# A change to a kernel

A Trainium2 kernel in raw Bass. Each change is traced through the code before it is run; then its result is given, and at the end why.

## The inputs

The reference program's inputs, by name, type and shape:

~~~text
L0_attn_a_x: float32 [16, 512, 128]
L0_attn_a_W_in: float32 [128, 512]
L0_attn_a_conv_w: float32 [4, 1, 256]
L0_attn_a_conv_b: float32 [256]
L0_attn_a_W_x: float32 [256, 96]
L0_attn_a_W_dt: float32 [64, 256]
L0_attn_a_b_dt: float32 [256]
L0_attn_a_A_log: float32 [256, 16]
L0_attn_a_D: float32 [256]
L0_attn_a_W_out: float32 [256, 128]
L0_attn_b_Wq: float32 [256, 128]
L0_attn_b_Wk: float32 [256, 128]
L0_attn_b_Wv: float32 [512, 128]
L0_attn_b_Wa: float32 [8, 128]
L0_attn_b_A_log: float32 [8]
L0_attn_b_dt_bias: float32 [8]
L0_attn_b_q_conv_w: float32 [256, 1, 4]
L0_attn_b_k_conv_w: float32 [256, 1, 4]
L0_attn_b_v_conv_w: float32 [512, 1, 4]
L0_attn_b_Wg: float32 [512, 128]
L0_attn_b_Wo: float32 [128, 512]
L0_attn_b_o_norm_w: float32 [64]
L0_ffn_gamma1: float32 [128]
L0_ffn_Wq: float32 [128, 128]
L0_ffn_bq: float32 [128]
L0_ffn_Wdown: float32 [128, 64]
L0_ffn_bdown: float32 [64]
L0_ffn_Wup: float32 [64, 256]
L0_ffn_bup: float32 [256]
L0_ffn_Wo: float32 [128, 128]
L0_ffn_bo: float32 [128]
L0_ffn_gamma2: float32 [128]
L0_ffn_Wg: float32 [128, 8]
L0_ffn_bg: float32 [8]
L0_ffn_We: float32 [8, 128, 128]
~~~

## The kernel

This version passes the check below. Parts that the changes do not touch are left out, as marked.

~~~python
import concourse.bass as bass
from concourse import mybir
from contextlib import ExitStack, contextmanager
F32 = mybir.dt.float32
BF16 = mybir.dt.bfloat16
ALU = mybir.AluOpType
ACT = mybir.ActivationFunctionType
AXX = mybir.AxisListType.X
P = 128
B = 16
T = 512
DM = 128
# ... lines 13 to 18 left out
TAPS = 4
PAD = TAPS - 1
FH = 16
HD = DM // FH
LAT = 64
EX = 8
RMS_EPS = 1e-6
RH = 8
RN = 32
RV = 64
HH = 2
J = RH // HH
# ... lines 31 to 33 left out
PCH = 32
# ... lines 35 to 39 left out
        self.i, self.c, self.slot = i, c, c % 2
    def index(self):
        return self.i * 2 + self.c
    def count(self, per=1, k=None):
        return self.i * (2 * per) + self.c * per + (per if k is None else k)
# ... lines 45 to 49 left out
    def __init__(self, eng, sem, per=0):
        self.eng, self.sem, self.per, self.i, self.n = eng, sem, per, 0, 0
# ... lines 52 to 60 left out
    def sb(name, shape, dt=F32):
        return ctx.enter_context(nc.sbuf_tensor(tag + name, shape, dt))
    def sem(name):
        return nc.alloc_semaphore(tag + name)
# ... lines 65 to 69 left out
def bc(ap, *shape):
    return ap.broadcast_to(list(shape))
# ... lines 72 to 76 left out
        last = nc.vector.bn_stats(stats[:, tb, :], src[:, tb, :])
# ... lines 78 to 80 left out
        last = nc.vector.bn_aggr(mv[:, tb, :], stats[:, tb, :])
# ... lines 82 to 86 left out
        last = nc.vector.tensor_scalar(dst[:, tb, :], src[:, tb, :], mv[:, tb, 0:1], rstd[:, tb:tb + 1],
                                       ALU.subtract, ALU.mult)
# ... lines 89 to 99 left out
    last = Batch(0, B - 1)
# ... lines 101 to 117 left out
def state_space(nc, x_in, x_out, w):
# ... lines 119 to 123 left out
    with layer_scope(nc) as ctx:
        sb, sem = alloc(nc, ctx)
# ... lines 126 to 154 left out
        ps = ctx.enter_context(nc.psum_tensor("ss_ps", [P, 8, 512], F32))
        weights_in, ident_ready, taps_ready = sem("ss_weights_in"), sem("ss_ident_ready"), sem("ss_taps_ready")
        a_exp, pool_step, pre_step = sem("ss_a_exp"), sem("ss_pool_step"), sem("ss_pre_step")
        x_loaded = [sem("ss_x_loaded0"), sem("ss_x_loaded1")]
        xc_ready, z_ready, zT_ps, zT_ready = sem("ss_xc_ready"), sem("ss_z_ready"), sem("ss_zT_ps"), sem("ss_zT_ready")
# ... lines 160 to 163 left out
        dt_ps, u_ready, abs_ready, dte_ready, ln_ready = sem("ss_dt_ps"), sem("ss_u_ready"), sem("ss_abs_ready"), sem("ss_dte_ready"), sem("ss_ln_ready")
# ... lines 165 to 168 left out
        NW = 9
# ... lines 170 to 222 left out
        def _(act):
# ... lines 224 to 226 left out
            def decays(mid, n):
                if n == 0:
                    act.wait_ge(dt_ready, mid.count())
                for ct in range(CT):
                    k = n * CT + ct
                    ring_wait(act, scan_done, mid, NK, k - RA + 1)
                    act.activation(dA[:, k % RA, :], dt[:, mid.slot, ct, :], ACT.Exp,
                                   scale=a_neg[:, ct, n:n + 1]).then_inc(dA_ready, 1)
# ... lines 235 to 280 left out
        def _(dve):
# ... lines 282 to 308 left out
            def finish(post, n):
# ... lines 310 to 317 left out
                if n == 15:
# ... lines 319 to 321 left out
                    nc.vector.tensor_tensor(xn[:, :, :], xc[:, post.slot, :, :],
                                            ps[:, EVEN, :].rearrange("p (n d) -> p n d", n=NT), ALU.add).then_inc(xn_ready, 1)
            def statistics(pre):
# ... lines 325 to 328 left out
                nc.vector.tensor_scalar(var[:, :], mv[:, :, 1], LN_EPS, None, ALU.add).then_inc(var_ready, 1)
            def prepare(pre, n):
                link = pre_link
                if n == 0:
                    dve.wait_ge(rstd_ready, pre.count())
                    normalise(nc, xt[:, pre.slot, :, :], z, mv, rstd).then_inc(z_ready, 1)
                if n == 6:
                    for ct in range(CT):
                        dve.wait_ge(h_sig, pre.count(CT, ct + 1))
                        nc.vector.scalar_tensor_tensor(out=h[:, pre.slot, ct, :], in0=ps[:, EVEN + ct, :], scalar=conv_b[:, ct:ct + 1],
                                                       in1=sig[:, ct, :], op0=ALU.add, op1=ALU.mult).then_inc(h_ready, 1)
                if n == 8:
                    for ct in range(CT):
                        dve.wait_ge(gate_sig, pre.count(CT, ct + 1))
                        nc.vector.tensor_tensor(gate[:, pre.slot, ct, :], sig[:, ct, :], ps[:, EVEN + ct, :],
                                                ALU.mult).then_inc(gate_ready, 1)
# ... lines 345 to 353 left out
                if n == 13:
                    dve.wait_ge(u_ready, pre.count(CT))
                    nc.vector.scalar_tensor_tensor(out=e[:, :, :], in0=u[:, :, :], scalar=-1.0, in1=u[:, :, :],
                                                   op0=ALU.mult, op1=ALU.max).then_inc(abs_ready, 1)
                if n == 15:
                    dve.wait_ge(ln_ready, pre.count())
                    nc.vector.scalar_tensor_tensor(out=dt[:, pre.slot, :, :], in0=u[:, :, :], scalar=0.0, in1=e[:, :, :],
                                                   op0=ALU.max, op1=ALU.add).then_inc(dt_ready, 1)
                    dve.wait_ge(dt_ready, pre.count())
                    dve.wait_ge(h_ready, pre.count(CT))
                    nc.vector.tensor_tensor(dth[:, pre.slot, :, :], dt[:, pre.slot, :, :], h[:, pre.slot, :, :], ALU.mult).then_inc(dth_ready, 1)
# ... lines 365 to 377 left out
        def _(pe):
            pe.wait_ge(ident_ready, 1)
            pe.wait_ge(taps_ready, 1)
            pe.wait_ge(weights_in, NW * 16)
# ... lines 382 to 402 left out
            def finish(post, pre, n):
                if n < LEFT:
                    add_state(post, ST - LEFT + n)
                if n == 14:
                    pe.wait_ge(yT_ready, post.count())
                    if pre:
                        pe.wait_ge(u_ready, pre.count(CT))
# ... lines 410 to 419 left out
            def prepare(mid, pre, n):
                if n == 1:
                    pe.wait_ge(z_ready, pre.count())
                    if mid:
                        pe.wait_ge(u_ready, mid.count(CT))
# ... lines 425 to 436 left out
                if n == 7:
                    for ct in range(CT):
                        pe.wait_ge(h_ready, pre.count(CT, ct + 1))
                        nc.tensor.matmul(ps[:, EVEN + ct, :], w_in[:, CH + ct * P:CH + (ct + 1) * P],
                                         zT[:, PAD:PAD + T], start=True, stop=True).then_inc(gate_ps, 1)
# ... lines 442 to 472 left out
def feed_forward(nc, tag, x_in, x_out, w):
# ... lines 474 to 476 left out
    with layer_scope(nc) as ctx:
        sb, sem = alloc(nc, ctx, tag)
        ident = sb("ident", [P, P])
        wq, wdown = sb("wq", [P, DM]), sb("wdown", [P, LAT])
# ... lines 481 to 500 left out
        ps = ctx.enter_context(nc.psum_tensor(tag + "ps", [P, 8, 512], F32))
        weights_in, pool_step, consts_ready, turned_ready = sem("weights_in"), sem("pool_step"), sem("consts_ready"), sem("turned_ready")
        pre_step, mid_step, post_step = sem("pre_step"), sem("mid_step"), sem("post_step")
        x_loaded = [sem("x_loaded0"), sem("x_loaded1")]
        xc_ready, var_ready, rstd_ready, z_ready = sem("xc_ready"), sem("var_ready"), sem("rstd_ready"), sem("z_ready")
# ... lines 506 to 518 left out
        NW = len(loads)
# ... lines 520 to 524 left out
        def _(sp):
# ... lines 526 to 530 left out
            def slot_free(n):
                sp.wait_ge(z_ready, n.count())
# ... lines 533 to 536 left out
            for dst, src in loads:
                sp.dma_start(dst, src).then_inc(weights_in, 16)
            batch_traffic(sp, load, store, slot_free)
            sp.wait_ge(stored, B * 16 + 16)
        @block.gpsimd
        def _(pool):
# ... lines 543 to 548 left out
            pool.memset(minus_half[:, :], -0.5).then_inc(consts_ready, 1)
            pool.wait_ge(consts_ready, 1)
            pool.wait_ge(weights_in, NW * 16)
            def values(n, tb):
# ... lines 553 to 557 left out
                pool.tensor_tensor(pv[:, tb % 2, :, :].rearrange("p (h d) g -> p h d g", d=HD),
                                   bc(s[:, tb, :, :].unsqueeze(2), P, FH, HD, FH),
                                   bc(by_dim(v[:, n.slot, tb, :]).unsqueeze(1), P, FH, HD, FH),
                                   ALU.mult).then_inc(pv_ready, 1)
            def body(post, mid, pre):
# ... lines 563 to 575 left out
                if pre:
                    pool.wait_ge(z_ready, pre.count())
                    pool.tensor_tensor(zb[:, pre.slot, :, :], z[:, :, :], bc(bo[:, :].unsqueeze(1), P, NT, DM),
                                       ALU.add).then_inc(zb_ready, 1)
                if mid:
                    values(mid, 2)
                if post:
                    pool.wait_ge(xc_ready, post.count())
                    pool.tensor_tensor(xr[:, :, :], x1[:, :, :], xc[:, post.slot, :, :], ALU.add).then_inc(xr_ready, 1)
# ... lines 585 to 588 left out
        def _(act):
            act.wait_ge(weights_in, NW * 16)
            def exponentials(n, tb):
                act.wait_ge(s_ready, n.count(NT, tb + 1))
                act.activation(s[:, tb, :, :], s[:, tb, :, :], ACT.Exp, scale=SCALE).then_inc(p_ready, 1)
# ... lines 594 to 604 left out
            def body(post, mid, pre):
                if post:
                    act.wait_ge(attnT_ps, post.count())
                    act.activation(attnT[:, :], ps[:, TURN, :], ACT.Copy).then_inc(attnT_ready, 1)
# ... lines 609 to 614 left out
                if post:
                    act.wait_ge(h2T_ps, post.count())
                    act.activation(h2T[:, :], ps[:, TURN, :], ACT.Copy, scale=g2[:, :]).then_inc(h2T_ready, 1)
# ... lines 618 to 621 left out
                if pre:
                    act.wait_ge(z_ready, pre.count())
# ... lines 624 to 628 left out
                    act.activation(hT[:, :], ps[:, KV0, :], ACT.Copy, scale=g1[:, :]).then_inc(hT_ready, 1)
# ... lines 630 to 640 left out
                if pre:
                    act.wait_ge(kv_ps, pre.count())
                    for a, dst in enumerate((kk[:, :, :], v[:, pre.slot, :, :])):
                        act.activation(dst, ps[:, KV0:KV0 + 2, :].rearrange("p b (m a x) -> p (b m) a x", a=2, x=DM)[:, :, a, :],
                                       ACT.Copy).then_inc(qkv_ready, 1)
                if post:
                    mixture(post, 2)
                if pre:
# ... lines 649 to 651 left out
                    act.activation(xc[:, pre.slot, :, :], xt[:, pre.slot, :, :], ACT.Copy).then_inc(xc_ready, 1)
# ... lines 653 to 656 left out
        def _(dve):
            dve.wait_ge(weights_in, NW * 16)
# ... lines 659 to 665 left out
            def statistics(n):
# ... lines 667 to 669 left out
                nc.vector.tensor_scalar(var[:, :], mv[:, :, 1], LN_EPS, None, ALU.add).then_inc(var_ready, 1)
            def normalised(n, mid):
# ... lines 672 to 676 left out
                normalise(nc, xt[:, n.slot, :, :], z, mv, rstd).then_inc(z_ready, 1)
                link(nc.vector.tensor_tensor(ms[:, :], rstd[:, :], rstd[:, :], ALU.mult))
                link(nc.vector.tensor_tensor(ms[:, :], ms[:, :], mv[:, :, 1], ALU.mult))
                nc.vector.tensor_scalar(ms[:, :], ms[:, :], RMS_EPS, None, ALU.add).then_inc(ms_ready, 1)
            def scores(n, tb):
# ... lines 682 to 687 left out
                nc.vector.tensor_tensor(qk[:, tb % 2, :, :].rearrange("p d (h g) -> p d h g", g=FH),
                                        bc(by_dim(ps[:, QB, tb * P:(tb + 1) * P]).unsqueeze(3), P, HD, FH, FH),
                                        bc(by_dim(kk[:, tb, :]).unsqueeze(2), P, HD, FH, FH),
                                        ALU.mult).then_inc(qk_ready, 1)
# ... lines 692 to 697 left out
            def weighted(n, tb):
# ... lines 699 to 702 left out
                nc.vector.tensor_reduce(out=attn[:, tb, :], in_=pv[:, tb % 2, :, :],
                                        op=ALU.add, axis=AXX).then_inc(o_done, 1)
                if tb == NT - 1:
                    dve.wait_ge(o_done, n.count(NT))
                    nc.vector.tensor_tensor(attn[:, :, :].rearrange("p n (h d) -> p (n h) d", d=HD),
                                            attn[:, :, :].rearrange("p n (h d) -> p (n h) d", d=HD),
                                            bc(tot[:, :, :].rearrange("p n h -> p (n h)").unsqueeze(2), P, NT * FH, HD),
                                            ALU.mult).then_inc(attn_ready, 1)
                    mid_link.end()
            def attended(n):
# ... lines 713 to 721 left out
                nc.vector.tensor_scalar(ms2[:, :], ms2[:, :], RMS_EPS, None, ALU.add).then_inc(ms2_ready, 1)
# ... lines 723 to 729 left out
            def gates(n):
# ... lines 731 to 733 left out
                nc.vector.tensor_tensor(lg[:, :, :], lg[:, :, :], bc(gsum[:, :].unsqueeze(2), P, NT, EX),
                                        ALU.mult).then_inc(gates_ready, 1)
            def experts(n, tb):
                dve.wait_ge(mixed, n.count(2 * NT, 2 * tb + 2))
                nc.vector.tensor_reduce(out=comb[:, tb, :], in_=mix[:, tb % 2, :, :],
                                        op=ALU.add, axis=AXX).then_inc(summed, 1)
                if tb == NT - 1:
# ... lines 741 to 743 left out
                    nc.vector.tensor_tensor(xn[:, :, :], xr[:, :, :], comb[:, :, :], ALU.add).then_inc(xn_ready, 1)
# ... lines 745 to 784 left out
        def _(pe):
            pe.wait_ge(weights_in, NW * 16)
            pe.wait_ge(consts_ready, 1)
# ... lines 788 to 807 left out
            def body(post, mid, pre):
# ... lines 809 to 843 left out
                if pre:
                    nc.tensor.matmul(ps[:, QB, :].rearrange("p (n d) -> p n d", n=NT), first[:, :],
                                     bc(b_q[:, :].unsqueeze(1), P, NT, DM), start=True, stop=False, skip_group_check=True)
                    for tb in range(NT):
                        last = nc.tensor.matmul(ps[:, QB, tb * P:(tb + 1) * P], hT[:, tb * P:(tb + 1) * P], wq[:, :],
# ... lines 849 to 860 left out
def normalised_columns(nc, x_in, zt_d):
    with layer_scope(nc) as ctx:
        sb, sem = alloc(nc, ctx)
        ident, minus_half = sb("nz_ident", [P, P]), sb("nz_minus_half", [P, NT])
        xt, z, zT = sb("nz_xt", [P, 2, NT, DM]), sb("nz_z", [P, NT, DM]), sb("nz_zT", [P, 2, PAD + T])
        stats, mv = sb("nz_stats", [P, NT + 1, 6]), sb("nz_mv", [P, NT, 2])
        var, rstd = sb("nz_var", [P, NT]), sb("nz_rstd", [P, NT])
        ps = ctx.enter_context(nc.psum_tensor("nz_ps", [P, 2, 512], F32))
        pool_step, consts_ready, dve_step = sem("nz_pool_step"), sem("nz_consts_ready"), sem("nz_dve_step")
        x_loaded = [sem("nz_x_loaded0"), sem("nz_x_loaded1")]
        stored = [sem("nz_stored0"), sem("nz_stored1")]
        var_ready, rstd_ready, z_ready = sem("nz_var_ready"), sem("nz_rstd_ready"), sem("nz_z_ready")
# ... lines 873 to 875 left out
        def _(sp):
            for a in range(2):
                sp.dma_start(xt[:, a, :, :], rows(x_in, a)).then_inc(x_loaded[a], 16)
            with sp.Fori(0, B // 2 - 1) as i:
                for a in range(2):
                    sp.wait_ge(z_ready, i * 2 + a + 1)
                    sp.dma_start(xt[:, a, :, :], rows(x_in, i * 2 + 2 + a)).then_inc(x_loaded[a], 16)
        @block.gpsimd
        def _(pool):
# ... lines 885 to 887 left out
            link(pool.memset(zT[:, :, 0:PAD], 0.0))
            pool.memset(minus_half[:, :], -0.5).then_inc(consts_ready, 1)
            pool.wait_ge(consts_ready, 1)
            with pool.Fori(0, B) as i:
# ... lines 892 to 894 left out
        def _(dve):
            link = Chain(dve, dve_step, 4)
            with dve.Fori(0, B // 2) as i:
                link.round(i)
                for a in range(2):
                    dve.wait_ge(x_loaded[a], i * 16 + 16)
                    norm_statistics(nc, link, xt[:, a, :, :], stats, mv)
                    nc.vector.tensor_scalar(var[:, :], mv[:, :, 1], LN_EPS, None, ALU.add).then_inc(var_ready, 1)
                    dve.wait_ge(rstd_ready, i * 2 + a + 1)
                    dve.wait_ge(zT_ps, i * 2 + a + 1)
                    normalise(nc, xt[:, a, :, :], z, mv, rstd).then_inc(z_ready, 1)
                link.end()
        @block.tensor
        def _(pe):
            pe.sem_inc(zT_ps, 1)
            pe.wait_ge(consts_ready, 1)
            with pe.Fori(0, B // 2) as i:
                for a in range(2):
                    pe.wait_ge(z_ready, i * 2 + a + 1)
# ... lines 914 to 918 left out
        def _(act):
# ... lines 920 to 922 left out
            act.wait_ge(consts_ready, 1)
            with act.Fori(0, B // 2) as i:
                for a in range(2):
                    act.wait_ge(zT_ps, i * 2 + a + 2)
                    act.wait_ge(stored[a], i * 16 + 16)
                    act.activation(zT[:, a, PAD:PAD + T], ps[:, 0, :], ACT.Copy).then_inc(zT_ready, 1)
                    act.wait_ge(zT_ready, i * 2 + a + 2)
                    act.dma_start(zt_d[:, i * 2 + a, :], zT[:, a, :]).then_inc(stored[a], 16)
            for a in range(2):
                act.wait_ge(stored[a], B // 2 * 16 + 16)
def projections(nc, zt_d, k_d, q_d, d_d, v_d, w):
    NP = T // PCH
    assert NP == B
    KD, VD = RH * RN, RH * RV
    VT = P // B
    NV = PCH // VT
    REP = RN // J
    V0, D0, SS = 4, 6, 6
# ... lines 941 to 947 stand in the diff
        zb = sb("pr_zb", [P, B, PAD + PCH])
        zc = sb("pr_zc", [P, 2, (PAD + PCH) * B])
        sg = sb("pr_sg", [P, 4, 512])
        act_kq = sb("pr_act_kq", [P, 4, 512])
        sq = sb("pr_sq", [P, 4, 512])
        root, inv = sb("pr_root", [P, 512]), sb("pr_inv", [P, 512])
        kq = sb("pr_kq", [P, 2, 2, HH, B, TCH])
        du, de = sb("pr_du", [P, HH, 512]), sb("pr_de", [P, HH, 512])
        dec = sb("pr_dec", [P, 2, HH, B, TCH])
        vv, vs = sb("pr_vv", [P, NV, VD]), sb("pr_vs", [P, 2, VD])
        rest, parts = sb("pr_rest", [P, NV, VD]), sb("pr_parts", [P, PARTS, NV, VD], BF16)
        ps = ctx.enter_context(nc.psum_tensor("pr_ps", [P, 8, 512], F32))
# ... lines 960 to 978 stand in the diff
            def body(post, mid, pre):
                if pre:
                    if mid:
                        sp.wait_ge(z_ready, mid.count())
                    sp.dma_start(zb[:, :, :], zt_d[:, :, bass.ds(pre.index() * PCH, PAD + PCH)]).then_inc(z_in, 16)
                if mid:
                    sp.wait_ge(lo_ready, mid.count(NV))
                    for part in range(PARTS):
                        for m in range(NV):
                            for h in range(HH):
                                sp.dma_start(v_d[part * HH + h, bass.ds(mid.index() * PCH + m * VT, VT)].rearrange("t (b j) v -> (t b) (j v)", j=J),
                                             parts[:, part, m, h * J * RV:(h + 1) * J * RV]).then_inc(v_stored, 16)
                    sp.wait_ge(kq_ready, mid.count(4))
                    for c in range(2):
                        for a, dst in enumerate((q_d, k_d)):
                            sp.dma_start(dst[mid.index() * 2 + c], kq[:, a, c, :, :, :].rearrange("p h b t -> p (h b t)")).then_inc(kq_stored, 16)
# ... lines 995 to 1001 left out
            for dst in (k_d, q_d, d_d):
                sp.dma_start(dst[2 * NP:2 * NP + 3], dst[0:3]).then_inc(d_stored, 16)
            sp.dma_start(v_d[:, T:T + PCH], v_d[:, 0:PCH]).then_inc(v_stored, 16)
            sp.wait_ge(d_stored, (NP * 2 + 3) * 16)
            sp.wait_ge(v_stored, (NP * PARTS * NV * HH + 1) * 16)
        @block.gpsimd
        def _(pool):
            link = Chain(pool, pool_step)
            link(pool.memset(head_sum[:, :, :], 1.0))
            link(pool.affine_select(out=head_sum[:, :, :], in_=head_sum[:, :, :], compare_op=ALU.is_ge, fill=0.0, base=0,
                                    pattern=[[-RN, J], [0, REP]], channel_multiplier=1))
            link(pool.affine_select(out=head_sum[:, :, :], in_=head_sum[:, :, :], compare_op=ALU.is_ge, fill=0.0, base=RN - 1,
                                    pattern=[[RN, J], [0, REP]], channel_multiplier=-1))
# ... lines 1015 to 1020 stand in the diff
                    pool.wait_ge(hi_ready, mid.count(NV, m + 1))
                    pool.tensor_tensor(rest[:, m, :], vv[:, m, :], parts[:, 0, m, :], ALU.subtract).then_inc(rest_ready, 1)
                    pool.wait_ge(mid_ready, mid.count(NV, m + 1))
                    pool.tensor_tensor(parts[:, 2, m, :], rest[:, m, :], parts[:, 1, m, :], ALU.subtract).then_inc(lo_ready, 1)
            pipelined(pool, body)
        @block.scalar
        def _(act):
            act.wait_ge(weights_in, NW * 16)
            act.activation(a_exp[:, :], a_log[:, :], ACT.Exp).then_inc(a_ready, 1)
            def value_sigmoid(n, m):
                act.wait_ge(v_ps, n.count(NV, m + 1))
                if m >= 2:
                    act.wait_ge(v_ready, n.count(NV, m - 1))
                act.activation(vs[:, m % 2, :], ps[:, V0 + m % 2, :], ACT.Sigmoid).then_inc(v_sig, 1)
            def upper_parts(n, m):
                act.wait_ge(v_ready, n.count(NV, m + 1))
                act.activation(parts[:, 0, m, :], vv[:, m, :], ACT.Copy).then_inc(hi_ready, 1)
                act.wait_ge(rest_ready, n.count(NV, m + 1))
# ... lines 1039 to 1045 stand in the diff
                    act.activation(sq[:, :, :], act_kq[:, :, :], ACT.Square).then_inc(kq_sq, 1)
                    value_sigmoid(mid, 1)
                    if post:
                        act.wait_ge(v_stored, post.count(PARTS * NV * HH * 16))
                    upper_parts(mid, 0)
                if pre:
                    act.wait_ge(z_in, pre.count(16))
                    act.activation(zc[:, pre.slot, :].rearrange("p (t b) -> p b t", b=B), zb[:, :, :], ACT.Copy).then_inc(z_ready, 1)
                if mid:
                    act.wait_ge(ss_ps, mid.count())
# ... lines 1056 to 1061 stand in the diff
                    act.activation(de[:, :, :], de[:, :, :], ACT.Exp, scale=-1.0).then_inc(de_ready, 1)
                    act.wait_ge(de_ready, mid.count())
                    act.activation(de[:, :, :], de[:, :, :], ACT.Ln, bias=1.0).then_inc(ln_ready, 1)
                    upper_parts(mid, 3)
                    act.wait_ge(dl_ready, mid.count())
                    if post:
                        act.wait_ge(d_stored, post.count(2 * 16))
                    for h in range(HH):
                        last = act.activation(dec[:, :, h, :, :].rearrange("p c b t -> p c t b"),
                                              du[:, h, :].rearrange("p (c t b) -> p c t b", b=B, c=2), ACT.Exp,
                                              scale=-1.0)
                    last.then_inc(d_ready, 1)
            pipelined(act, body)
# ... lines 1075 to 1082 stand in the diff
            def values(n, m):
                dve.wait_ge(v_sig, n.count(NV, m + 1))
                nc.vector.tensor_tensor(vv[:, m, :], vs[:, m % 2, :], ps[:, V0 + m % 2, :], ALU.mult).then_inc(v_ready, 1)
            def body(post, mid, pre):
                if mid:
                    link.round(mid)
                    dve.wait_ge(kq_sig, mid.count())
                    nc.vector.tensor_tensor(act_kq[:, :, :], sg[:, :, :], ps[:, 0:4, :], ALU.mult).then_inc(kq_silu, 1)
                    dve.wait_ge(d_ps, mid.count())
                    if post:
                        dve.wait_ge(d_ready, post.count())
                    for h in range(HH):
                        last = nc.vector.tensor_scalar(du[:, h, :], ps[:, D0 + h, :], dt_b[:, h:h + 1], None, ALU.add)
                    link(last)
                    nc.vector.scalar_tensor_tensor(out=de[:, :, :], in0=du[:, :, :], scalar=-1.0, in1=du[:, :, :],
                                                   op0=ALU.mult, op1=ALU.max).then_inc(du_ready, 1)
                    if post:
                        dve.wait_ge(lo_ready, post.count(NV))
                    values(mid, 0)
                    values(mid, 1)
                    dve.wait_ge(root_ready, mid.count())
                    link(nc.vector.tensor_scalar(inv[:, :], root[:, :], 1e-6, None, ALU.add))
# ... lines 1105 to 1110 stand in the diff
                        for h in range(HH):
                            n = a * HH + h
                            dve.wait_ge(inv_ps, mid.count(4, n + 1))
                            nc.vector.tensor_tensor(kq[:, a, :, h, :, :].rearrange("p c b t -> p c t b"),
                                                    act_kq[:, n, :].rearrange("p (c t b) -> p c t b", b=B, c=2),
                                                    ps[:, SS + (n + 1) % 2, :].rearrange("p (c t b) -> p c t b", b=B, c=2),
                                                    ALU.mult).then_inc(kq_ready, 1)
                    dve.wait_ge(ln_ready, mid.count())
                    link(nc.vector.scalar_tensor_tensor(out=du[:, :, :], in0=du[:, :, :], scalar=0.0, in1=de[:, :, :],
                                                        op0=ALU.max, op1=ALU.add))
                    for h in range(HH):
                        last = nc.vector.tensor_scalar(du[:, h, :], du[:, h, :], a_exp[:, h:h + 1], None, ALU.mult)
# ... lines 1123 to 1126 left out
        def _(pe):
            pe.wait_ge(taps_ready, 1)
            pe.wait_ge(consts_ready, 1)
            pe.wait_ge(weights_in, NW * 16)
            def values(n, m):
                if m >= 2:
                    pe.wait_ge(v_ready, n.count(NV, m - 1))
                for tap in range(TAPS):
                    last = nc.tensor.matmul(ps[:, V0 + m % 2, :], zc[:, n.slot, (tap + VT * m) * B:(tap + VT * (m + 1)) * B],
                                            cv[:, tap, :], start=(tap == 0), stop=(tap == TAPS - 1))
# ... lines 1137 to 1149 stand in the diff
                        last = nc.tensor.matmul(ps[:, D0 + h, :], wa_rep[:, h, :, :].rearrange("p j n -> p (j n)"),
                                                zc[:, mid.slot, PAD * B:(PAD + PCH) * B], start=True, stop=True)
                    last.then_inc(d_ps, 1)
                    values(mid, 0)
                    values(mid, 1)
                    pe.wait_ge(kq_sq, mid.count())
                    pe.wait_ge(du_ready, mid.count())
                    for n in range(4):
                        last = nc.tensor.matmul(ps[RN * n:RN * (n + 1), SS, :], head_sum[:, :, :].rearrange("p j r -> p (j r)"),
# ... lines 1159 to 1164 stand in the diff
                        if n >= 2:
                            pe.wait_ge(kq_ready, mid.count(4, n - 1))
                        nc.tensor.matmul(ps[:, SS + (n + 1) % 2, :], spread[:, n, :, :].rearrange("p j r -> p (j r)"),
                                         inv[:, :], start=True, stop=True).then_inc(inv_ps, 1)
            pipelined(pe, body)
def recurrence(nc, k_d, q_d, d_d, v_d, sq_d):
    SR = 2 * TCH
    NB = SR // BLK
    PC = P // NC
    TL = 4
    XW = B // TL * RV
# ... lines 1176 to 1180 left out
    with layer_scope(nc) as ctx:
        sb, sem = alloc(nc, ctx)
# ... lines 1183 to 1185 left out
        kq = sb("rc_kq", [P, SR, HH * TL, 2, J, J])
# ... lines 1187 to 1191 left out
        neg_head, one_head = sb("rc_neg_head", [P, J]), sb("rc_one_head", [P, J])
        own8, own, key_rows = sb("rc_own8", [P, TL, 2, J]), sb("rc_own", [P, J]), sb("rc_key_rows", [P, 1])
        ps = ctx.enter_context(nc.psum_tensor("rc_ps", [P, 8, 512], F32))
        RB, TB = 6, 7
        UB = ((0, 1, 2, 4), (1, 2, 3, 5))
        pool_step, consts_ready, dve_step, masks_ready = sem("rc_pool_step"), sem("rc_consts_ready"), sem("rc_dve_step"), sem("rc_masks_ready")
# ... lines 1198 to 1210 left out
        def _(sp):
            def load_kq(par, chunk):
                for dst, src in ((kc, k_d), (qc, q_d)):
                    sp.dma_start(dst[:, par, :, :].rearrange("p g t -> p (g t)"), src[chunk]).then_inc(kq_in[par], 16)
# ... lines 1215 to 1221 left out
            def store(slot, t0, n):
                for g in range(G):
                    x, m = g % B // TL, g % TL
                    row = 32 * x + 16 + J * m
                    sp.dma_start(sq_d[J * g:J * g + J, bass.ds(t0, n), :],
                                 delta[row:row + J, slot, 0:n, g // B, m * RV:(m + 1) * RV]).then_inc(ring_out[slot], 16)
# ... lines 1228 to 1250 left out
        def _(pool):
# ... lines 1252 to 1258 left out
            for m, value in ((neg_head, -1.0), (one_head, 1.0)):
                link(pool.memset(m[:, :], value))
                link(pool.affine_select(out=m[:, :], in_=m[:, :], compare_op=ALU.is_ge, fill=0.0, base=0,
                                        pattern=[[-RN, J]], channel_multiplier=1))
                link(pool.affine_select(out=m[:, :], in_=m[:, :], compare_op=ALU.is_ge, fill=0.0, base=RN - 1,
                                        pattern=[[RN, J]], channel_multiplier=-1))
            link(pool.memset(own8[:, :, 0, :], -1.0))
            link(pool.memset(own8[:, :, 1, :], 1.0))
            link(pool.affine_select(out=own8[:, :, :, :], in_=own8[:, :, :, :], compare_op=ALU.is_ge, fill=0.0, base=0,
                                    pattern=[[-32, TL], [-16, 2], [-J, J]], channel_multiplier=1))
            link(pool.affine_select(out=own8[:, :, :, :], in_=own8[:, :, :, :], compare_op=ALU.is_ge, fill=0.0, base=J - 1,
                                    pattern=[[32, TL], [16, 2], [J, J]], channel_multiplier=-1))
            pool.memset(kq[:, 0, :, :, :, :], 0.0).then_inc(consts_ready, 1)
            with pool.Fori(0, T // SR // ROUNDS) as turns:
                for i in (turns * ROUNDS + u for u in range(ROUNDS)):
                    for s in range(SR):
# ... lines 1275 to 1277 left out
                        for h in range(HH):
                            for p in range(2):
                                pool.wait_ge(state_ready, piece(i, s, h, p))
                                c0, c1 = COLS[p]
                                g0, g1 = h * B + c0 // RV, h * B + c1 // RV
                                pool.tensor_tensor(faded[:, h, c0:c1].rearrange("p (g v) -> p g v", v=RV),
                                                   state[:, h, c0:c1].rearrange("p (g v) -> p g v", v=RV),
                                                   bc(dc[:, par, g0:g1, s % TCH].unsqueeze(2), P, g1 - g0, RV),
                                                   ALU.mult).then_inc(faded_ready, 1)
        @block.vector
        def _(dve):
# ... lines 1289 to 1292 left out
            dve.wait_ge(consts_ready, 1)
            link(nc.vector.tensor_reduce(out=own[:, :], in_=own8[:, :, :, :].rearrange("p x a m -> p m (x a)"), op=ALU.add, axis=AXX))
            link(nc.vector.tensor_reduce(out=key_rows[:, :], in_=own[:, :], op=ALU.add, axis=AXX))
            nc.vector.tensor_scalar(key_rows[:, :], key_rows[:, :], -0.5, 0.5, ALU.mult, ALU.add).then_inc(masks_ready, 1)
            dve.sem_inc(arg_ready, PIECES)
            def own_part(i, s, h):
# ... lines 1299 to 1302 left out
                nc.vector.tensor_tensor(delta[:, slot, s % BLK, h, :].rearrange("p (g v) -> p g v", v=RV),
                                        ps[:, RB, 0:XW].rearrange("p (g v) -> p g v", v=RV),
                                        bc(own[:, :].unsqueeze(2), P, J, RV), ALU.mult).then_inc(delta_ready, 1)
            def add(i, s, h, p):
# ... lines 1307 to 1310 left out
                nc.vector.tensor_tensor(arg[:, h, c0:c1].rearrange("p (b w) -> p b w", b=n),
                                        faded[:, h, c0:c1].rearrange("p (b w) -> p b w", b=n),
                                        ps[:, b0:b0 + n, 0:XW], ALU.add).then_inc(arg_ready, 1)
# ... lines 1314 to 1325 left out
        def _(act):
            def place_heads(a, par, j, first, n):
                src, head = ((kc, neg_head), (qc, one_head))[a]
                at = (par * TCH + a + first) % SR
                return act.activation(kq[:, at:at + n, :, a, :, j],
                                      src[:, par, :, first:first + n].rearrange("p (c m) t -> p t c m", m=J), ACT.Copy,
                                      scale=head[:, j:j + 1])
# ... lines 1333 to 1343 left out
            def copy_turned(slot):
                act.activation(kt[:, slot, :, :, :], ps[:, TB, :].rearrange("p (t a m) -> p t a m", t=GRP, a=HH),
                               ACT.Copy, scale=key_rows[:, :]).then_inc(kt_copied, 1)
            act.wait_ge(consts_ready, 1)
# ... lines 1348 to 1372 left out
        def _(pe):
# ... lines 1374 to 1402 left out
            pe.wait_ge(consts_ready, 1)
# ... lines 1404 to 1436 left out
def outputs(nc, x_in, x_out, zt_d, sq_d, w):
    VD = RH * RV
    NVT = VD // P
    OT, WO = 4, 6
    with layer_scope(nc) as ctx:
        sb, sem = alloc(nc, ctx)
# ... lines 1443 to 1449 left out
        ps = ctx.enter_context(nc.psum_tensor("po_ps", [P, 8, 512], F32))
        weights_in, pool_step, consts_ready, dve_step = sem("po_weights_in"), sem("po_pool_step"), sem("po_consts_ready"), sem("po_dve_step")
# ... lines 1452 to 1460 left out
        def _(sp):
            for dst, src in ((wg[:, :], w["Wg"]), (wo[:, :, :], w["Wo"].rearrange("(c p) n -> p c n", p=P)),
                             (onorm[0:RV, :], w["o_norm_w"]), (onorm[RV:P, :], w["o_norm_w"])):
                sp.dma_start(dst, src).then_inc(weights_in, 16)
            sp.sem_inc(stored, 16)
            def body(post, mid, pre):
                if pre:
# ... lines 1468 to 1470 left out
                    sp.dma_start(zT[:, pre.slot, :], zt_d[:, pre.index(), PAD:PAD + T]).then_inc(loaded[pre.slot], 16)
# ... lines 1472 to 1481 left out
            sp.wait_ge(stored, B * 16 + 16)
        @block.gpsimd
        def _(pool):
# ... lines 1485 to 1487 left out
            pool.memset(minus_half[:, :, :], -0.5).then_inc(consts_ready, 1)
            pool.wait_ge(consts_ready, 1)
            def body(post, mid, pre):
                if mid:
# ... lines 1492 to 1495 left out
                    pool.tensor_tensor(y[:, mid.slot, :, :].rearrange("p n (h v) -> p (n h) v", v=RV),
                                       o[:, :, :].rearrange("p n (h v) -> p (n h) v", v=RV),
                                       bc(rms[:, :, :].rearrange("p n h -> p (n h)").unsqueeze(2), P, NT * RH, RV),
                                       ALU.mult).then_inc(y_ready, 1)
            pipelined(pool, body)
        @block.scalar
        def _(act):
            def body(post, mid, pre):
# ... lines 1504 to 1513 left out
                if post:
                    for tb in range(NT):
                        act.wait_ge(oT_ps, post.count(NT, tb + 1))
                        act.activation(oT[:, tb % 2, :], ps[:, OT + tb % 2, :], ACT.Copy).then_inc(oT_ready, 1)
            pipelined(act, body)
        @block.vector
        def _(dve):
            dve.wait_ge(weights_in, 4 * 16)
            nc.vector.tensor_tensor(wo[:, :, :], wo[:, :, :], bc(onorm[:, :].unsqueeze(2), P, NVT, DM),
                                    ALU.mult).then_inc(wo_ready, 1)
            link = Chain(dve, dve_step, 1)
            def body(post, mid, pre):
                if mid:
# ... lines 1527 to 1530 left out
                    nc.vector.tensor_tensor(o[:, :, :], s[:, mid.slot, :, :], e[:, :, :], ALU.mult).then_inc(o_ready, 1)
# ... lines 1532 to 1534 left out
                    nc.vector.tensor_scalar(ssum[:, :, :], ssum[:, :, :], 1.0 / RV, 1e-5, ALU.mult, ALU.add).then_inc(ss_ready, 1)
                    dve.wait_ge(eg_ready, mid.count())
                    nc.vector.tensor_tensor(o[:, :, :], o[:, :, :], eg[:, :, :], ALU.mult).then_inc(oe_ready, 1)
                    link.end()
                if post:
# ... lines 1540 to 1542 left out
                    nc.vector.tensor_tensor(xn[:, :, :], ps[:, WO + post.slot, :].rearrange("p (n d) -> p n d", n=NT), xt[:, :, :],
                                            ALU.add).then_inc(xn_ready, 1)
            pipelined(dve, body)
        @block.tensor
        def _(pe):
            pe.wait_ge(wo_ready, 1)
            pe.wait_ge(consts_ready, 1)
# ... lines 1550 to 1591 left out
def kernel(**inputs):
# ... lines 1593 to 1599 left out
    taps = {"L0_attn_b_" + n for n in ("q_conv_w", "k_conv_w", "v_conv_w")}
# ... lines 1601 to 1624 left out
~~~

## The check

Each version is built for the chip and then run in the instruction-level simulator with its race detector on. The run must end, and the outputs must be finite and agree with the reference within bounds. A version can fail by a data race, a semaphore race, a deadlock, NaN or inf, wrong values, a read of memory that it has not written, or a refusal by the build. The simulator fills memory that was never written with NaN and refuses most reads of bytes that still belong to an earlier tile. The race detector takes semaphore waits and drains, with what follows from them, as order. Queue order serves between TensorE's matmuls and transposes, except in the row-tile case below; on another engine it does not order a compute instruction's write after an earlier compute instruction's read, whatever the distance. It also counts as data races, when nothing orders them, two engines on one PSUM bank and 32-partition quadrant, reads included; two matmuls from different row tiles of one tiling mode into one bank and quadrant; and two Pool instructions in which different Q7 cores both read or both write the same 16 partitions, the cores being counted from each operand's start partition. A wait on an engine's compute instruction covers its earlier compute instructions. Most reads of SBUF or PSUM bytes last written under another tensor's name are refused, padding included.

## Change 1, to the kernel above

~~~diff
--- before.py
+++ after.py
@@ -941,7 +941,8 @@
     with layer_scope(nc) as ctx:
         sb, sem = alloc(nc, ctx)
         wq, wk, wv = sb("pr_wq", [P, KD]), sb("pr_wk", [P, KD]), sb("pr_wv", [P, VD])
-        cq, ck, cv = sb("pr_cq", [P, TAPS, KD]), sb("pr_ck", [P, TAPS, KD]), sb("pr_cv", [P, TAPS, VD])
+        cv, taps = sb("pr_cv", [P, TAPS, VD]), sb("pr_taps", [P, 2, HH, TAPS])
+        u = sb("pr_u", [P, 2, 4, (PAD + PCH) * B])
         wa, wa_rep = sb("pr_wa", [P, RH]), sb("pr_wa_rep", [P, HH, J, RN])
         a_log, dt_b, a_exp = sb("pr_a_log", [P, HH]), sb("pr_dt_b", [P, HH]), sb("pr_a_exp", [P, HH])
         head_sum, spread = sb("pr_head_sum", [P, J, REP]), sb("pr_spread", [P, 4, J, RN])
@@ -960,19 +961,23 @@
         weights_in, pool_step, consts_ready, a_ready, taps_ready = sem("pr_weights_in"), sem("pr_pool_step"), sem("pr_consts_ready"), sem("pr_a_ready"), sem("pr_taps_ready")
         dve_step, root_ready = sem("pr_dve_step"), sem("pr_root_ready")
         z_in, z_ready = sem("pr_z_in"), sem("pr_z_ready")
-        kq_ps, kq_sig, kq_silu, kq_sq, ss_ps, inv_ready, inv_ps, kq_ready = sem("pr_kq_ps"), sem("pr_kq_sig"), sem("pr_kq_silu"), sem("pr_kq_sq"), sem("pr_ss_ps"), sem("pr_inv_ready"), sem("pr_inv_ps"), sem("pr_kq_ready")
+        u_ps, u_ready, last_tap, conv_done = sem("pr_u_ps"), sem("pr_u_ready"), sem("pr_last_tap"), sem("pr_conv_done")
+        kq_sig, kq_silu, kq_sq, ss_ps, inv_ready, inv_ps, kq_ready = sem("pr_kq_sig"), sem("pr_kq_silu"), sem("pr_kq_sq"), sem("pr_ss_ps"), sem("pr_inv_ready"), sem("pr_inv_ps"), sem("pr_kq_ready")
         d_ps, du_ready, de_ready, ln_ready, dl_ready, d_ready = sem("pr_d_ps"), sem("pr_du_ready"), sem("pr_de_ready"), sem("pr_ln_ready"), sem("pr_dl_ready"), sem("pr_d_ready")
         v_ps, v_sig, v_ready = sem("pr_v_ps"), sem("pr_v_sig"), sem("pr_v_ready")
         hi_ready, rest_ready, mid_ready, lo_ready = sem("pr_hi_ready"), sem("pr_rest_ready"), sem("pr_mid_ready"), sem("pr_lo_ready")
         d_stored, kq_stored, v_stored = sem("pr_d_stored"), sem("pr_kq_stored"), sem("pr_v_stored")
         block = ctx.enter_context(nc.Block())
-        NW = 7 + 2 * J
+        NW = 5 + 2 * HH + 2 * J
+        CONV = 4 * (TAPS - 1)
         @block.sync
         def _(sp):
             for dst, src in ((wq[:, :], w["Wq"]), (wk[:, :], w["Wk"]), (wv[:, :], w["Wv"]), (wa[:, :], w["Wa"])):
                 sp.dma_start(dst, src).then_inc(weights_in, 16)
-            for dst, src, n in ((cq, w["q_conv_w"], KD), (ck, w["k_conv_w"], KD), (cv, w["v_conv_w"], VD)):
-                sp.dma_start(dst[:, :, :], bc(src.unsqueeze(0), P, TAPS, n)).then_inc(weights_in, 16)
+            sp.dma_start(cv[:, :, :], bc(w["v_conv_w"].unsqueeze(0), P, TAPS, VD)).then_inc(weights_in, 16)
+            for a, src in enumerate((w["q_conv_w"], w["k_conv_w"])):
+                for h in range(HH):
+                    sp.dma_start(taps[:, a, h, :], src[:, h * P:(h + 1) * P].rearrange("t p -> p t")).then_inc(weights_in, 16)
             for j in range(J):
                 sp.dma_start(a_log[RN * j:RN * (j + 1), :], bc(w["A_log"][j:j + 1, :], RN, HH)).then_inc(weights_in, 16)
                 sp.dma_start(dt_b[RN * j:RN * (j + 1), :], bc(w["dt_bias"][j:j + 1, :], RN, HH)).then_inc(weights_in, 16)
@@ -1015,6 +1020,7 @@
             link(pool.memset(spread[:, :, :, :], 0.0))
             for n in range(4):
                 diagonal(pool, link, spread[:, n, :, :], -RN * n, [[-REP, J], [0, RN]])
+            pool.memset(u[:, 0, :, 0:PAD * B], 0.0)
             pool.drain().then_inc(consts_ready, 1)
             def body(post, mid, pre):
                 for m in range(NV if mid else 0):
@@ -1039,7 +1045,7 @@
                 act.activation(parts[:, 1, m, :], rest[:, m, :], ACT.Copy).then_inc(mid_ready, 1)
             def body(post, mid, pre):
                 if mid:
-                    act.wait_ge(kq_ps, mid.count())
+                    act.wait_ge(conv_done, mid.count(CONV))
                     act.activation(sg[:, :, :], ps[:, 0:4, :], ACT.Sigmoid).then_inc(kq_sig, 1)
                     value_sigmoid(mid, 0)
                     act.wait_ge(kq_silu, mid.count())
@@ -1056,6 +1062,18 @@
                     act.activation(root[:, :], ps[:, SS, :], ACT.Sqrt).then_inc(root_ready, 1)
                     value_sigmoid(mid, 2)
                     upper_parts(mid, 1)
+                if pre:
+                    if post:
+                        act.wait_ge(conv_done, post.count(CONV))
+                    if mid:
+                        act.activation(u[:, pre.slot, :, 0:PAD * B], u[:, mid.slot, :, PCH * B:(PAD + PCH) * B], ACT.Copy)
+                    act.wait_ge(u_ps, pre.count())
+                    act.activation(u[:, pre.slot, :, PAD * B:(PAD + PCH) * B], ps[:, 0:4, :], ACT.Copy).then_inc(u_ready, 1)
+                    act.wait_ge(u_ready, pre.count())
+                    for n in range(4):
+                        act.activation(ps[:, n, :], ps[:, n, :], ACT.Copy,
+                                       scale=taps[:, n // HH, n % HH, TAPS - 1:TAPS]).then_inc(last_tap, 1)
+                if mid:
                     value_sigmoid(mid, 3)
                     upper_parts(mid, 2)
                     act.wait_ge(du_ready, mid.count())
@@ -1075,8 +1093,8 @@
         @block.vector
         def _(dve):
             dve.wait_ge(weights_in, NW * 16)
-            for c, m, n in ((cq, wq, KD), (ck, wk, KD), (cv, wv, VD)):
-                nc.vector.tensor_tensor(c[:, :, :], c[:, :, :], bc(m[:, :].unsqueeze(1), P, TAPS, n), ALU.mult)
+            dve.wait_ge(consts_ready, 1)
+            nc.vector.tensor_tensor(cv[:, :, :], cv[:, :, :], bc(wv[:, :].unsqueeze(1), P, TAPS, VD), ALU.mult)
             nc.vector.tensor_copy(wa_rep[:, :, :, :], bc(wa[:, :].rearrange("p (h j) -> p h j", h=HH).unsqueeze(3), P, HH, J, RN)).then_inc(taps_ready, 1)
             dve.wait_ge(a_ready, 1)
             link = Chain(dve, dve_step, 3)
@@ -1105,6 +1123,17 @@
                     nc.vector.reciprocal(inv[:, :], inv[:, :]).then_inc(inv_ready, 1)
                     values(mid, 2)
                     values(mid, 3)
+                if pre:
+                    for tap in range(TAPS - 1):
+                        for n in range(4):
+                            if tap == 0:
+                                dve.wait_ge(last_tap, pre.count(4, n + 1))
+                            else:
+                                dve.wait_ge(conv_done, pre.count(CONV, 4 * (tap - 1) + n + 1))
+                            nc.vector.scalar_tensor_tensor(out=ps[:, n, :], in0=u[:, pre.slot, n, tap * B:(tap + PCH) * B],
+                                                           scalar=taps[:, n // HH, n % HH, tap:tap + 1], in1=ps[:, n, :],
+                                                           op0=ALU.mult, op1=ALU.add).then_inc(conv_done, 1)
+                if mid:
                     if post:
                         dve.wait_ge(kq_stored, post.count(4 * 16))
                     for a in range(2):
@@ -1137,13 +1166,6 @@
                 last.then_inc(v_ps, 1)
             def body(post, mid, pre):
                 if mid:
-                    pe.wait_ge(z_ready, mid.count())
-                    for n, (c, h) in enumerate(((cq, 0), (cq, 1), (ck, 0), (ck, 1))):
-                        for tap in range(TAPS):
-                            last = nc.tensor.matmul(ps[:, n, :], c[:, tap, h * P:(h + 1) * P],
-                                                    zc[:, mid.slot, tap * B:(tap + PCH) * B],
-                                                    start=(tap == 0), stop=(tap == TAPS - 1))
-                    last.then_inc(kq_ps, 1)
                     if post:
                         pe.wait_ge(kq_ready, post.count(4))
                     for h in range(HH):
@@ -1159,6 +1181,15 @@
                                                 sq[:, n, :], start=True, stop=True)
                     last.then_inc(ss_ps, 1)
                     values(mid, 2)
+                if pre:
+                    pe.wait_ge(z_ready, pre.count())
+                    if mid:
+                        pe.wait_ge(kq_silu, mid.count())
+                    for n, (m, h) in enumerate(((wq, 0), (wq, 1), (wk, 0), (wk, 1))):
+                        last = nc.tensor.matmul(ps[:, n, :], m[:, h * P:(h + 1) * P], zc[:, pre.slot, PAD * B:(PAD + PCH) * B],
+                                                start=True, stop=True)
+                    last.then_inc(u_ps, 1)
+                if mid:
                     values(mid, 3)
                     pe.wait_ge(inv_ready, mid.count())
                     for n in range(4):
~~~

### Trace

1. The hunks in order.
 - Buffers: `cq`, `ck` leave; `taps` [128,2,2,4] and `u` [128,2,4,560] enter.
 - Semaphores: `kq_ps` leaves; `u_ps`, `u_ready`, `last_tap`, `conv_done` enter. `NW = 5 + 2 * HH + 2 * J`, `CONV` = 12.
 - SP: four transposing loads into `taps`; `cv` is still loaded.
 - Pool: `memset(u[:, 0, :, 0:PAD * B])` before the drain.
 - ACT: the sigmoid waits on `conv_done`; a `pre` block copies history, evacuates banks 0-3 to `u`, and scales the banks in place.
 - DVE: a wait on `consts_ready`, only `cv` folded, and a `pre` block of 12 multiply-adds.
 - PE: the 16 convolution matmuls leave, with `z_ready` mid and `kq_ps`; four plain projections for `pre` enter.

2. Weight count. Loads are 4 matrices, 1 for `cv`, 4 for `taps`, and 2·4 for `a_log` and `dt_b`: 17. `NW` = 5+4+8 = 17, so waits at 272 cover everything. Each `taps` load matches [128,4] to a `t p -> p t` view of [4,128], with columns 0-127 then 128-255 of KD = 256. If the last dimension is strided, the Trainium skill says this costs one descriptor per element: 512 short runs, well below the 65,535 limit per engine. PE, ACT and DVE all wait on `weights_in` before reading `wq`, `taps` or `wv`. Loads are sound.

3. Space. Removed: 2·4·256·4 = 8,192 bytes per partition. Added: 17,920 + 64. The growth is 9,792 bytes. The printed large buffers (`sg`, `act_kq`, `sq`, `kq`, `vv`, `rest` at 8 KiB each, `parts` 12 KiB, and so on) come to roughly 110-130 KiB, far from about 208 KiB.

4. Does the algebra hold? Formerly tap t multiplied `zc[t*B : (t+32)*B]` by `cq[tap]`, which was weight times tap coefficient. Now u = z·w, and tap t multiplies `u[..., tap*B:(tap+32)*B]` by a coefficient per output column, which is now the partition. Tap 3 starts at 48, exactly the newly written 512 columns, and is the ACT scaling; taps 0-2 are added by DVE. Bank n uses `taps[n // 2, n % 2]`, and PE fills banks in the order wq0, wq1, wk0, wk1. History for a chunk is the previous `u[512:560]`, copied to 0:48; the first chunk has zeros. The values agree up to rounding.

5. Who writes `u` before its first read? Chunk 0, slot 0: Pool zeros 0:48, and the drain before `consts_ready` covers it; DVE waits on that. ACT writes 48:560. Chunk 1, slot 1: `mid` is chunk 0, so ACT copies slot 0's 512:560 and then writes the rest. Chunk 2, slot 0 and chunk 15, slot 1 do likewise. DVE's wait on `last_tap` follows both ACT writes on ACT's queue, so it covers the uncounted pad copy too. No unwritten byte is read.

6. Are rewrites of `u` ordered? For chunk 2, ACT waits `conv_done` at post.count(12) = 12, after DVE's last read of chunk 0. ACT's own read of slot 0's tail, made while handling chunk 1, precedes `u_ready`, and ACT waited on `u_ready` = 2 then; the rewrite is therefore after that read by a semaphore. The Pool memset precedes through DVE's `consts_ready` wait and `conv_done`. The pad copy's source was awaited by `u_ready` one body earlier. Closed.

7. PSUM banks 0-3. PE projects `pre` after `kq_silu` of `mid`; that DVE product follows the ACT sigmoid through `kq_sig`, so both readers are finished. ACT reads after `u_ps`. In-place scaling follows `act.wait_ge(u_ready, pre.count())`, closing ACT's write-after-read. DVE tap 0 on bank n waits for `last_tap` n+1, while ACT may be on a later bank only. Tap 1 bank 0 waits `conv_done` 1, tap 2 bank 3 waits 8: each is the previous write of that bank. The sigmoid waits at 12, 24, ..., 192. DVE's later product gets its ordering after its own writes through ACT and `kq_sig`. V, decay and norm work sits in banks 4-7. No bank is met by two engines.

8. Legality. The DVE instruction has one PSUM tensor, one SBUF tensor and a [P,1] scalar, all starting at partition 0. ACT takes [P,1] scales and writes fp32 to PSUM. Matmul outputs are 512 columns, one bank. The Pool memset starts at partition 0, so its core split matches its neighbours. These are allowed forms.

9. What went with the removed PE block? The `z_ready` wait for `mid` is replaced by the wait made when that chunk was `pre`, earlier on the same queue. ACT's overwrite of `zc[pre.slot]` still follows its `v_ps` wait for post's value 3, the last PE reader of that slot, in the previous body. `sq` is guarded by ACT's former `ss_ps` wait. For `act_kq`, DVE's reads at the end of a body are followed by `link(...)` on the `du` update; Chain's body is not printed, but ACT also waits for that body's `dl_ready` before it gives the next `kq_sig`. The old `kq_ps` increment came before PE's wait for `kq_ready` of post at 4, so it had given `act_kq` no cover for banks 2 and 3; nothing is lost.

10. Could the new order deadlock? First body: SP loads, ACT gives `z_ready` 1, PE `u_ps` 1, ACT `u_ready` and four `last_tap`, DVE 12 `conv_done`. Middle body: ACT sigmoid needs only last body's `conv_done`; DVE silu; PE `d_ps`, values 0 and 1; ACT square; PE `ss_ps`, value 2 (needs `v_ready` 1), then `u_ps` (needs `z_ready`, which ACT gives before `ss_ps`). ACT takes `root`, sigmoid 2 and part 1, then the `pre` block, which needs PE and the `conv_done` of post, already given.

11. The tight point is DVE `values(mid, 3)`, placed before its `pre` block and needing ACT's sigmoid 3, which now follows ACT's `pre` block. ACT's block waits for `conv_done` of post, not of `pre`, so there is no loop back to DVE. PE value 3 needs `v_ready` 2, already given. DVE then convolves and goes on to `inv_ps`, which PE gives after `inv_ready`. With `pre` absent at the end, every added block is skipped consistently on three engines. No cycle is found.

12. Semaphores. Each new one has a single incrementing engine, in queue order; the largest value is 192. No wait can be met by differing increments.

13. Weighing. No printed line yields a fault. The riskiest access is the in-place PSUM chain over `u`'s two slots, closed by `u_ready`, `last_tap` and the `conv_done` wait for post. What remains uncertain is the left-out `pipelined` and the builder's view of the strided `taps` loads. The forecast is a pass.

Verdict before the run: it passes the check (chance of passing: 83 in 100).

### Result

The version was refused by the build.

~~~text
ValueError: Your last dimension for in_L0_attn_b_q_conv_w ap.ap=[[1, 128], [256, 4]] isn't contiguous! This results in O(n) DMAs for 1 element each. Fix or silence with `dma_start(..., allow_slow_non_contiguous=True)` or `with nc.allow_non_contiguous_dma(reason=...)`, which add [1, 1] padding
  line 1653, in kernel: hybrid(nc, ins, out)
  line 1619, in hybrid: projections(nc, zt_d, k_d, q_d, d_d, v_d, b)
  line 973, in projections: @block.sync
  line 980, in _: sp.dma_start(taps[:, a, h, :], src[:, h * P:(h + 1) * P].rearrange("t p -> p t")).then_inc(weights_in, 16)
~~~

## Trying a fix

The build refuses the load into `taps[:, a, h, :]`. Its source, `src[:, h * P:(h + 1) * P].rearrange("t p -> p t")`, walks 128 columns at step 1 and then 4 taps at step 256, as `[[1, 128], [256, 4]]` says. The last dimension jumps a row of KD = 256 elements, so each run is one element. All four transposing loads that the change added share the slip; the message stops at the first. A repair can load in rows and put each channel's coefficient on its own partition on chip. Setting the permission flag would only silence the refusal. Broadcasting whole rows, clearing all but the diagonal on Pool and summing on DVE needs no PSUM and changes no value. The readers of `taps` must then wait for DVE instead of `weights_in`.

~~~diff
--- before.py
+++ after.py
@@ -943,4 +943,5 @@
         wq, wk, wv = sb("pr_wq", [P, KD]), sb("pr_wk", [P, KD]), sb("pr_wv", [P, VD])
         cv, taps = sb("pr_cv", [P, TAPS, VD]), sb("pr_taps", [P, 2, HH, TAPS])
+        tap_rows = sb("pr_tap_rows", [P, 2 * HH * TAPS, P])
         u = sb("pr_u", [P, 2, 4, (PAD + PCH) * B])
         wa, wa_rep = sb("pr_wa", [P, RH]), sb("pr_wa_rep", [P, HH, J, RN])
@@ -978,5 +979,6 @@
             for a, src in enumerate((w["q_conv_w"], w["k_conv_w"])):
                 for h in range(HH):
-                    sp.dma_start(taps[:, a, h, :], src[:, h * P:(h + 1) * P].rearrange("t p -> p t")).then_inc(weights_in, 16)
+                    r = (a * HH + h) * TAPS
+                    sp.dma_start(tap_rows[:, r:r + TAPS, :], bc(src[:, h * P:(h + 1) * P].unsqueeze(0), P, TAPS, P)).then_inc(weights_in, 16)
             for j in range(J):
                 sp.dma_start(a_log[RN * j:RN * (j + 1), :], bc(w["A_log"][j:j + 1, :], RN, HH)).then_inc(weights_in, 16)
@@ -1022,4 +1024,8 @@
                 diagonal(pool, link, spread[:, n, :, :], -RN * n, [[-REP, J], [0, RN]])
             pool.memset(u[:, 0, :, 0:PAD * B], 0.0)
+            pool.wait_ge(weights_in, NW * 16)
+            for sign in (1, -1):
+                link(pool.affine_select(out=tap_rows[:, :, :], in_=tap_rows[:, :, :], compare_op=ALU.is_ge, fill=0.0, base=0,
+                                        pattern=[[0, 2 * HH * TAPS], [-sign, P]], channel_multiplier=sign))
             pool.drain().then_inc(consts_ready, 1)
             def body(post, mid, pre):
@@ -1034,4 +1040,5 @@
             act.wait_ge(weights_in, NW * 16)
             act.activation(a_exp[:, :], a_log[:, :], ACT.Exp).then_inc(a_ready, 1)
+            act.wait_ge(taps_ready, 1)
             def value_sigmoid(n, m):
                 act.wait_ge(v_ps, n.count(NV, m + 1))
@@ -1096,4 +1103,5 @@
             dve.wait_ge(consts_ready, 1)
             nc.vector.tensor_tensor(cv[:, :, :], cv[:, :, :], bc(wv[:, :].unsqueeze(1), P, TAPS, VD), ALU.mult)
+            nc.vector.tensor_reduce(out=taps[:, :, :, :].rearrange("p a h t -> p (a h t)"), in_=tap_rows[:, :, :], op=ALU.add, axis=AXX)
             nc.vector.tensor_copy(wa_rep[:, :, :, :], bc(wa[:, :].rearrange("p (h j) -> p h j", h=HH).unsqueeze(3), P, HH, J, RN)).then_inc(taps_ready, 1)
             dve.wait_ge(a_ready, 1)
~~~

Every load now ends in 128 adjacent elements, and four loads keep `NW` at 17. The two selections leave the column equal to the partition, so each sum is one coefficient. `consts_ready` orders Pool before DVE, and `taps_ready` orders the sums before ACT, whose `last_tap` orders DVE's later reads. `tap_rows` adds 8 KiB per partition, likely well within space. The risks are Pool's left-out `Chain` and a fault in the pipeline that the refusal hid; a pass is likelier. Chance of passing: 80 in 100.

The patched version passed the check.

The pass confirms that loading each row in contiguous halves and taking the diagonal on chip cures the refusal; the patched version was not run on a chip. The plan's "Broadcasting whole rows" is not exact: each load takes 128 of a row's 256 columns. It gives up 8 KiB per partition, and `consts_ready` now also waits for the weights. The `taps_ready` wait was not tested alone. In the forecast, "Every load now ends in 128 adjacent elements" holds only for the four tap loads; the load of `cv` ends in 512.

## Why change 1 failed

The deciding rule comes from the message: in a raw Bass kernel such as this one, `dma_start` refuses a last dimension that is not contiguous unless a permission is given on the call or by a context. The Trainium skill's page "DMA: Bandwidth & Descriptors" gives the cost behind it, one descriptor per element, and advises a contiguous last dimension. Before the change, `bc(src.unsqueeze(0), P, TAPS, n)` kept the row's adjacent elements last, so the same matrices loaded without complaint.

On a chip. The build refuses this version, so no program exists and nothing reaches a chip.

The trace in hindsight. Step 2 went wrong. It saw that the last dimension might be strided, wrote "this costs one descriptor per element: 512 short runs, well below the 65,535 limit per engine", and closed with "Loads are sound". It assumed that a pattern within the descriptor limit is one the builder accepts, and treated the cost as the only consequence. The printed call settled the "If": `"t p -> p t"` on a slice of a [4, 256] matrix leaves stride 256 last. Step 13 named the builder's view of these loads as uncertain, yet still forecast a pass; its "No printed line yields a fault" is false, since the printed load is the line that the build refuses.

Step 9 says that ACT gets its cover for `zc[pre.slot]` from a `v_ps` wait for post's value 3; that wait is in `value_sigmoid(mid, 3)` of the preceding body, so the point holds. Step 8 checked engine operands but no DMA pattern.

To carry over. When a change to a raw Bass kernel adds a DMA whose DRAM side is rearranged so that the last dimension has a stride above 1, work out its [step, count] pairs and expect the build to refuse it unless permission is given explicitly; being below the descriptor limit does not make the builder accept it.
